# A change to a kernel

A Trainium2 kernel in raw Bass. Each change is traced through the code before it is run; then its result is given, and at the end why.

## The inputs

From the reference program:

~~~python
kernel_name = 'mk_xattn_ffn_d2_seqx_r8_a1cca8'
~~~

The reference program's inputs, by name, type and shape:

~~~text
x: float32 [16, 128, 128]
ctx_1024: float32 [16, 128, 128]
mask_BxS2_if1: int32 [16, 128]
L0_xattn_Wq: float32 [128, 128]
L0_xattn_bq: float32 [128]
L0_xattn_Wk: float32 [128, 128]
L0_xattn_bk: float32 [128]
L0_xattn_Wv: float32 [128, 128]
L0_xattn_bv: float32 [128]
L0_xattn_Wo: float32 [128, 128]
L0_xattn_bo: float32 [128]
L0_ffn_norm_weight: float32 [128]
L0_ffn_gate_w: float32 [8, 128]
L0_ffn_w1: float32 [8, 256, 128]
L0_ffn_b1: float32 [8, 256]
L0_ffn_w2: float32 [8, 128, 256]
L0_ffn_b2: float32 [8, 128]
L1_xattn_Wq: float32 [128, 128]
L1_xattn_Wk: float32 [128, 128]
L1_xattn_Wv: float32 [128, 128]
L1_xattn_Wo: float32 [128, 128]
L1_ffn_w_gate: float32 [512, 128]
L1_ffn_w_up: float32 [512, 128]
L1_ffn_w_down: float32 [128, 512]
~~~

## The kernel

This version passes the check below. Parts that the changes do not touch are left out, as marked.

~~~python
from contextlib import ExitStack
from dataclasses import dataclass
from typing import Callable
import concourse.bass as bass
from concourse import mybir
ALU = mybir.AluOpType
ACT = mybir.ActivationFunctionType
AX_X = mybir.AxisListType.X
F32 = mybir.dt.float32
BF16 = mybir.dt.bfloat16
I32 = mybir.dt.int32
U32 = mybir.dt.uint32
P = 128
B = 16
T = B * P
D = 128
# ... lines 17 to 20 left out
G = 4
NG = B // G
GT = G * P
E = 8
HID = 256
M = HID // P
F = 512
# ... lines 28 to 32 left out
MAGIC = 1.5 * 2.0 ** 23
# ... lines 34 to 45 left out
def wait(eng, sem, value):
    if isinstance(value, int) and value <= 0:
        return
    eng.wait_ge(sem, value)
def exists(b):
    return not isinstance(b, int) or 0 <= b < B
# ... lines 52 to 55 left out
def batch_of(x_all, b):
    return x_all[:, bass.ds(b, 1), :].rearrange("p b d -> p (b d)")
# ... lines 58 to 66 left out
        self.eng, self.sem, self.base, self.n = eng, sem, base, 0
    def step(self, ins):
        self.n += 1
        ins.then_inc(self.sem, 1)
# ... lines 71 to 120 left out
class Queries:
    def __init__(self, nc, ctx, c):
        def sb(name, shape, dt):
            return ctx.enter_context(nc.sbuf_tensor("q1_" + name, shape, dt))
        def sem(name):
            return ctx.enter_context(nc.semaphore("q1_" + name))
        self.c = c
        self.full, self.rest = sb("full", [P, GT], F32), sb("rest", [P, GT], F32)
# ... lines 129 to 131 left out
        self.st_ready, self.stats_step, self.xn_ready, self.turned, self.xt_ready = (
            sem("st_ready"), sem("stats_step"), sem("xn_ready"), sem("turned"), sem("xt_ready"))
# ... lines 134 to 138 left out
    def stats(self, dve, g, batches=range(G)):
        for j in batches:
            dve.bn_stats(self.st[:, j, :], batch_of(self.c["x"], g * G + j)).then_inc(self.st_ready, 1)
# ... lines 142 to 144 left out
    def root(self, pool, g):
        wait(pool, self.stats_step, g * (STAT_STEPS + 1) + STAT_STEPS)
        pool.tensor_tensor(self.rstd[:], self.vareps[:], self.c["half"][:, 0:G], ALU.pow).then_inc(self.stats_step, 1)
    def normalise(self, dve, g, batches=range(G)):
        wait(dve, self.stats_step, (g + 1) * (STAT_STEPS + 1))
        for j in batches:
            dve.tensor_scalar(self.xn[:, j, :], batch_of(self.c["x"], g * G + j), self.mean[:, j:j + 1],
                              self.rstd[:, j:j + 1], ALU.subtract, ALU.mult).then_inc(self.xn_ready, 1)
    def normalise_group(self, pool, g):
# ... lines 154 to 159 left out
        pool.tensor_tensor(self.xn[:], self.xn[:], spread(self.rstd), ALU.mult).then_inc(self.xn_ready, G - 1)
    def turn(self, pe, g, bank):
        wait(pe, self.xn_ready, (g + 1) * G)
        for j in range(G):
            last = pe.transpose(bank[:, j * P:(j + 1) * P], self.xn[:, j, :], self.c["ident"][:])
        last.then_inc(self.turned, 1)
    def copy_turned(self, act, g, bank):
        wait(act, self.turned, g + 1)
        act.activation(self.xn_t[:], bank, ACT.Copy).then_inc(self.xt_ready, 1)
    def project(self, pe, g, bank):
        wait(pe, self.xt_ready, g + 1)
# ... lines 171 to 175 left out
    def leave(self, pool, g):
        wait(pool, self.copied, 2 * (g + 1))
        pool.tensor_tensor(self.rest[:], self.full[:], self.parts(g)[:, 0, :], ALU.subtract).then_inc(self.rest_ready, 1)
    def split(self, dve, g):
        wait(dve, self.rest_ready, g + 1)
        dve.tensor_copy(self.parts(g)[:, 1, :], self.rest[:]).then_inc(self.split_step, 1)
# ... lines 182 to 184 left out
    def store_part(self, eng, g, n, signal):
        wait(eng, self.split_step, 2 * (g + 1))
# ... lines 187 to 191 left out
class Tokens:
    STEPS = STAT_STEPS + 3
    def __init__(self, nc, ctx, c):
        def sb(name, shape):
            return ctx.enter_context(nc.sbuf_tensor("tok_" + name, shape, F32))
# ... lines 197 to 199 left out
        self.stats_step, self.tk_ready = (
            ctx.enter_context(nc.semaphore("tok_" + n)) for n in ("stats_step", "tk_ready"))
# ... lines 202 to 205 left out
    def square(self, dve, g, stages=(0, 1)):
        cols, vareps = bass.ds(g * G, G), self.c["vareps"]
        for stage in stages:
            dve.wait_ge(self.stats_step, g * self.STEPS + STAT_STEPS + stage)
            if stage == 0:
                dve.tensor_scalar(self.tmp[:, cols], vareps[:, cols], -EPS_LN, None, ALU.add).then_inc(self.stats_step, 1)
            else:
                dve.scalar_tensor_tensor(out=vareps[:, bass.ds(g * G + B, G)], in0=vareps[:, cols], scalar=EPS_RMS,
                                         in1=self.tmp[:, cols], op0=ALU.mult, op1=ALU.add).then_inc(self.stats_step, 1)
    def root(self, pool, g):
        def both(tile):
            return tile[:].rearrange("p (n b) -> p n b", n=2)[:, :, bass.ds(g * G, G)]
        wait(pool, self.stats_step, g * self.STEPS + STAT_STEPS + 2)
        pool.tensor_tensor(both(self.c["rstd"]), both(self.c["vareps"]), self.c["half"][:, 0:2 * G]
                           .rearrange("p (n b) -> p n b", n=2), ALU.pow).then_inc(self.stats_step, 1)
    def normalise(self, dve, g, batches=range(G)):
        wait(dve, self.stats_step, (g + 1) * self.STEPS)
        for j in batches:
            b = g * G + j
            dve.tensor_scalar(batch_of(self.tk, b), batch_of(self.c["x"], b), self.c["mean"][:, bass.ds(b, 1)],
                              self.c["rstd"][:, bass.ds(b + B, 1)], ALU.subtract, ALU.mult).then_inc(self.tk_ready, 1)
# ... lines 227 to 237 left out
    def scales(self, dve):
        dve.tensor_scalar(self.x_scl[:], self.c["rstd"][:, 0:B], 1.0, None, ALU.add).then_inc(self.tk_ready, 1)
        dve.scalar_tensor_tensor(out=self.x_off[:], in0=self.c["mean"][:], scalar=-1.0,
                                 in1=self.c["rstd"][:, 0:B], op0=ALU.mult, op1=ALU.mult).then_inc(self.tk_ready, 1)
# ... lines 242 to 248 left out
class Inputs:
    STEPS = 5
    def __init__(self, nc, ctx, c):
        def sb(name, shape):
            return ctx.enter_context(nc.sbuf_tensor("in_" + name, shape, F32))
# ... lines 254 to 257 left out
        self.stats_step, self.xh_ready, self.scale_step = (
            ctx.enter_context(nc.semaphore("in_" + n)) for n in ("stats_step", "xh_ready", "scale_step"))
# ... lines 260 to 264 left out
    def root(self, pool, g):
        wait(pool, self.stats_step, g * (STAT_STEPS + 1) + STAT_STEPS)
        pool.tensor_tensor(self.of_group(self.c["rstd"], g), self.of_group(self.c["vareps"], g), self.c["half"][:, 0:G],
                           ALU.pow).then_inc(self.stats_step, 1)
    def normalise(self, dve, g, batches=range(G)):
        wait(dve, self.stats_step, (g + 1) * (STAT_STEPS + 1))
        for j in batches:
            b = g * G + j
            dve.tensor_scalar(batch_of(self.xh, b), batch_of(self.c["x"], b), self.c["mean"][:, bass.ds(b, 1)],
                              self.c["rstd"][:, bass.ds(b, 1)], ALU.subtract, ALU.mult).then_inc(self.xh_ready, 1)
    def scales(self, dve, g, stages=(0, 1, 2)):
        x_max, scl, inv, gate_scl, up_scl = (self.of_group(tile, g) for tile in
                                             (self.max, self.scl, self.inv, self.gate_scl, self.up_scl))
        ch = Chain(dve, self.scale_step, g * self.STEPS)
        for stage in stages:
            ch.n = stage
            if stage == 0:
                wait(dve, self.xh_ready, (g + 1) * G)
                ch.step(dve.tensor_reduce(x_max, self.xh[:, bass.ds(g * G, G), :], AX_X, ALU.max,
                                          apply_absolute_value=True))
            elif stage == 1:
                ch.settle()
                ch.step(dve.tensor_scalar(scl, x_max, 1e-5, 1.0 / 127.0, ALU.max, ALU.mult))
            else:
                ch.settle()
                ch.step(dve.reciprocal(inv, scl))
                ch.step(dve.tensor_scalar(gate_scl, scl, self.c["w_scale"][:, 0:1], None, ALU.mult))
                ch.step(dve.tensor_scalar(up_scl, scl, self.c["w_scale"][:, 1:2], None, ALU.mult))
                assert ch.n == self.STEPS
    def round(self, act, g, batches=range(G)):
        wait(act, self.scale_step, (g + 1) * self.STEPS)
        for j in batches:
            act.activation(batch_of(self.c["xr"], g * G + j), batch_of(self.xh, g * G + j), ACT.Identity,
                           bias=self.c["magic"][:, 0:1], scale=self.inv[:, bass.ds(g * G + j, 1)])\
               .then_inc(self.c["fma_ready"], 1)
# ... lines 300 to 308 left out
def main_kernel(nc, t):
    with ExitStack() as ctx:
        def sb(name, shape, dt):
            return ctx.enter_context(nc.sbuf_tensor(name, shape, dt))
        c = {
# ... lines 314 to 325 left out
            "ffn_wq": sb("ffn_wq", [P, 3, F], BF16),
# ... lines 327 to 332 left out
            "weights_in": ctx.enter_context(nc.semaphore("weights_in")),
            "fma_ready": ctx.enter_context(nc.semaphore("fma_ready")),
            "warm_silu": sb("warm_silu", [P, 1], F32),
            "expert_in": [ctx.enter_context(nc.semaphore(f"expert_in{n}")) for n in range(2)],
            "late_stored": ctx.enter_context(nc.semaphore("late_stored")),
            "last_stored": ctx.enter_context(nc.semaphore("last_stored")),
            "parts": sb("parts", [P, 2 * NG, PARTS, GT], BF16),
            "parts_stored": ctx.enter_context(nc.semaphore("parts_stored")),
            "rows_in": [[ctx.enter_context(nc.semaphore(f"rows_in{layer}_{r}")) for r in range(SLOTS)]
# ... lines 342 to 346 left out
            "cleared": ctx.enter_context(nc.semaphore("cleared")),
            "rows_clear": ctx.enter_context(nc.semaphore("rows_clear")),
            "rows_set": ctx.enter_context(nc.semaphore("rows_set")),
            "late_in": ctx.enter_context(nc.semaphore("late_in")),
            "gate_in": ctx.enter_context(nc.semaphore("gate_in")),
            "xn_ready": ctx.enter_context(nc.semaphore("xn_ready")),
            "xt_ready": ctx.enter_context(nc.semaphore("xt_ready")),
            "copied": ctx.enter_context(nc.semaphore("copied")),
            "rest_ready": ctx.enter_context(nc.semaphore("rest_ready")),
            "third_ready": ctx.enter_context(nc.semaphore("third_ready")),
            "v_ready": [ctx.enter_context(nc.semaphore(f"v{layer}_ready")) for layer in range(2)],
            "max_done": [ctx.enter_context(nc.semaphore(f"max_done{layer}")) for layer in range(2)],
            "exp_done": [ctx.enter_context(nc.semaphore(f"exp_done{layer}")) for layer in range(2)],
            "pv_done": [ctx.enter_context(nc.semaphore(f"pv_done{layer}")) for layer in range(2)],
            "ot_ready": [ctx.enter_context(nc.semaphore(f"ot_ready{layer}")) for layer in range(2)],
            "x_ready": [ctx.enter_context(nc.semaphore(f"x_ready{layer}")) for layer in range(2)],
            "st_ready": [ctx.enter_context(nc.semaphore(f"st_ready{layer}")) for layer in range(2)],
            "shifted": [ctx.enter_context(nc.semaphore(f"shifted{layer}")) for layer in range(2)],
            "h_ready": ctx.enter_context(nc.semaphore("h_ready")),
            "y_read": ctx.enter_context(nc.semaphore("y_read")),
            "b_read": ctx.enter_context(nc.semaphore("b_read")),
            "quant_step": ctx.enter_context(nc.semaphore("quant_step")),
            "neg_laid": [ctx.enter_context(nc.semaphore(f"neg_laid{r}_")) for r in range(SLOTS)],
# ... lines 370 to 418 left out
def context(nc, t, c):
    x_all, ident, identb, upper = c["x"], c["ident"], c["identb"], c["upper"]
    attn_w, k_rows, q_rows, ctx_t, mean, rstd = (c["attn_w"], c["k_rows"], c["q_rows"], c["ctx_t"], c["mean"], c["rstd"])
    with ExitStack() as ph:
        def sb(name, shape, dt):
            return ph.enter_context(nc.sbuf_tensor(name, shape, dt))
        def sem(name):
            return ph.enter_context(nc.semaphore(name))
        N = len(UNITS)
        xn, xn_t = c["inputs"].xh, sb("xn_t", [P, NG, GT], F32)
        rest = sb("rest", [P, N, GT], F32)
# ... lines 430 to 433 left out
        ph.enter_context(nc.psum_tensor("ps_free", [P, 2, GT], F32))
        ps_x = ph.enter_context(nc.psum_tensor("ps_x", [P, 2, GT], F32))
        ps_p = ph.enter_context(nc.psum_tensor("ps_p", [P, 2, GT], F32))
        ps_v = ph.enter_context(nc.psum_tensor("ps_v", [P, 2, GT], F32))
# ... lines 438 to 444 left out
        xn_ready, t_done, xt_ready = c["xn_ready"], sem("t_done"), c["xt_ready"]
# ... lines 446 to 451 left out
        def load_ctx(eng, g):
            eng.dma_start(ctx_t[:, g * GT:(g + 1) * GT], t["ctx_t"][:, g * GT:(g + 1) * GT]).then_inc(ctx_in[g], 16)
        def load_w(eng, layer, m, signal):
            eng.dma_start(attn_w[:, layer, m, :], t[f"L{layer}_" + ("Wq", "Wk", "Wv", "Wo")[m]]).then_inc(signal, 16)
        def on_sync(sp):
# ... lines 457 to 460 left out
            for n, row in enumerate(("bv", "bo")):
                sp.dma_start(c["row_bias"][:, n, :], t[row].to_broadcast([P, D])).then_inc(row_in, 16)
# ... lines 463 to 478 left out
        def on_gpsimd(pool):
# ... lines 480 to 499 left out
            def root(n):
                a, b = roots[n]
                pool.wait_ge(stats_step, STAT_STEPS if n == 0 else 2 * STAT_STEPS + 1)
                pool.tensor_tensor(rstd[:, a:b], c["vareps"][:, a:b], c["half"][:, a:b], ALU.pow).then_inc(stats_step, 1)
            def third(n):
                pool.wait_ge(second_ready, split_before(n) + 1)
                pool.tensor_tensor(parts[:, n, 2], rest[:, n], parts[:, n, 1], ALU.subtract).then_inc(third_ready, 1)
# ... lines 507 to 519 left out
        def on_vector(dve):
            dve.memset(k_rows[:].rearrange("p s h t -> p (s h t)").bitcast(U32), 0).then_inc(rows_clear, 1)
            def measure(n):
                a, b = groups[n]
                dve.wait_ge(x_in[n], 16)
                for j in range(a, b):
                    dve.bn_stats(c["st"][:, j, :], x_all[:, j, :]).then_inc(stats_ready, 1)
# ... lines 527 to 535 left out
            def normalise(g):
                dve.wait_ge(stats_step, (1 if g == 0 else 2) * (STAT_STEPS + 1) + (g > 1))
                for b in range(g * G, (g + 1) * G):
                    dve.tensor_scalar(xn[:, b, :], x_all[:, b, :], mean[:, b:b + 1], rstd[:, b:b + 1],
                                      ALU.subtract, ALU.mult).then_inc(xn_ready, 1)
            def leave(n):
                bias = c["attn_bias"][:, 1:2] if UNITS[n][0] == "k" else c["attn_bias"][:, 0:1]
                dve.wait_ge(copied, n + 1)
                dve.scalar_tensor_tensor(out=rest[:, n], in0=ps_p[:, n % 2, :], scalar=bias, in1=parts[:, n, 0],
                                         op0=ALU.add, op1=ALU.subtract).then_inc(rest_ready, 1)
# ... lines 546 to 552 left out
            dve.tensor_copy(parts[:, FAST, 1], rest[:, FAST]).then_inc(fast_split, 1)
            dve.wait_ge(fast_split, 1)
            dve.tensor_tensor(parts[:, FAST, 2], rest[:, FAST], parts[:, FAST, 1], ALU.subtract).then_inc(fast_split, 1)
            dve.wait_ge(mask_in, 16)
            dve.tensor_scalar(mask_b[:], mask_i[:], 0, MASKED, ALU.is_equal, ALU.mult).then_inc(mask_ready, 1)
# ... lines 558 to 569 left out
        def on_tensor(pe):
            def turn(g):
                pe.wait_ge(xn_ready, (g + 1) * G)
                wait(pe, xt_ready, g - 1)
                for j in range(G):
                    last = pe.transpose(ps_x[:, g % 2, j * P:(j + 1) * P], xn[:, g * G + j, :], ident[:])
                last.then_inc(t_done, 1)
            def values(g):
                wait(pe, v_ready, g - 1)
                for j in range(G):
                    last = pe.matmul(ps_v[:, g % 2, j * D:(j + 1) * D], ctx_t[:, (g * G + j) * P:(g * G + j + 1) * P],
                                     attn_w[:, 0, 2, :], start=True, stop=True)
                last.then_inc(v_done, 1)
            for n, (kind, g) in enumerate(UNITS):
# ... lines 584 to 591 left out
                else:
# ... lines 593 to 598 left out
                    pe.wait_ge(xt_ready, g + 1)
# ... lines 600 to 603 left out
        def on_scalar(act):
            for n, (a, b) in enumerate(groups):
                act.dma_start(x_all[:, a:b], t["x"][a:b].rearrange("b s d -> s b d")).then_inc(x_in[n], 16)
# ... lines 607 to 613 left out
            def copy_turned(g):
                act.wait_ge(t_done, g + 1)
                act.activation(xn_t[:, g, :], ps_x[:, g % 2, :], ACT.Copy).then_inc(xt_ready, 1)
            def second(n):
                act.wait_ge(rest_ready, n + 1)
                act.activation(parts[:, n, 1], rest[:, n], ACT.Copy).then_inc(second_ready, 1)
# ... lines 620 to 636 left out
def attention(nc, t, c, layer):
    x_all, ident, identb, attn_w = c["x"], c["ident"], c["identb"], c["attn_w"]
    k_rows, q_rows, rows_in = c["k_rows"], c["q_rows"], c["rows_in"][layer]
    with ExitStack() as ph:
        def psum(name, shape, dt):
            return ph.enter_context(nc.psum_tensor(f"{name}{layer}", shape, dt))
        def sem(name):
            return ph.enter_context(nc.semaphore(f"{name}{layer}"))
        def head(q, j):
            return (q // 2) * PAIR + 2 * j + q % 2
# ... lines 647 to 668 left out
        ot_ready, ot_back, o_step = c["ot_ready"][layer], sem("ot_back"), sem("o_step")
        oot_done, oot_ready, y_done, y_copied, x_ready = (
            sem("oot_done"), sem("oot_ready"), sem("y_done"), sem("y_copied"), c["x_ready"][layer])
        st_ready, cleared = c["st_ready"][layer], c["cleared"]
        n_loads = 2 if layer == 0 else 3
        queries, last = c["q1"], NG - 1
        inputs = c["tokens"] if layer == 0 else c["inputs"]
# ... lines 676 to 729 left out
        def on_tensor(pe, beside):
# ... lines 731 to 758 left out
            def values(b, q):
                n, s = b * NQ + q, b % 2
                if q == 0:
                    wait(pe, vaug_ready, b + 1)
                    wait(pe, ot_ready, b)
# ... lines 764 to 767 left out
                for j in range(HQ):
                    pair = v_aug[:, s, head(q, j) // 2].rearrange("p a c -> p (a c)")
# ... lines 770 to 773 left out
            def turn_maxima(b):
                wait(pe, neg_step, 2 * b + 2)
                wait(pe, negt_ready, b)
                wait(pe, ot_ready, b - 2)
                pe.transpose(ps_n, upper_halves(b % 2, 0, P), identb[:]).then_inc(negt_done, 1)
            def output_read(b):
                if lent(b):
                    wait(pe, y_copied, b + 1)
                else:
                    wait(pe, x_ready, b + 1)
            def turn_back(b):
                wait(pe, ot_ready, b + 1)
# ... lines 786 to 797 left out
            if layer == 0:
# ... lines 799 to 801 left out
                pe.wait_ge(c["xt_ready"], NG)
# ... lines 803 to 805 left out
            else:
                pe.wait_ge(c["b_read"], NG)
                pe.wait_ge(queries.copied, 2 * last)
            for b in STEPS:
# ... lines 810 to 827 left out
                if layer == 1 and b == 2:
                    pe.wait_ge(queries.xt_ready, NG)
# ... lines 830 to 850 left out
        def on_vector(dve, beside):
# ... lines 852 to 855 left out
            def maxima(b, pair):
                wait(dve, scored, b * NQ + 2 * pair + 2)
# ... lines 858 to 868 left out
            def normalise_output(b):
# ... lines 870 to 874 left out
                dve.tensor_tensor(o[:, s, :].rearrange("p (h d) -> p h d", h=H), heads[:, :, 0:DK],
                                  inv[:, s, :].unsqueeze(2).to_broadcast([P, H, DK]), ALU.mult).then_inc(o_step, 1)
            def residual(b):
                wait(dve, y_done, b + 1)
                dve.tensor_tensor(batch_of(x_all, b), ps_y, batch_of(x_all, b), ALU.add).then_inc(x_ready, 1)
            def stats(b):
                wait(dve, x_ready, b + 1)
                dve.bn_stats(batch_of(c["st"], b), batch_of(x_all, b)).then_inc(st_ready, 1)
# ... lines 883 to 912 left out
        def on_scalar(act, beside):
# ... lines 914 to 918 left out
            def copy_sums(b):
                wait(act, pv_done, (b + 1) * NQ)
                act.activation(o_t[:, b % 2, :], ps_v, ACT.Copy).then_inc(ot_ready, 1)
# ... lines 922 to 929 left out
            def copy_projected(b):
                wait(act, y_done, b + 1)
                wait(act, x_ready, b - 1)
# ... lines 933 to 966 left out
        def on_gpsimd(pool, beside):
# ... lines 968 to 982 left out
            def add_projected(b):
                wait(pool, y_copied, b + 1)
                pool.tensor_tensor(batch_of(x_all, b), y[:, b % 2, :], batch_of(x_all, b), ALU.add).then_inc(x_ready, 1)
            for b in STEPS:
# ... lines 987 to 992 left out
                if exists(b - 2) and lent(b - 2):
# ... lines 994 to 997 left out
                if j == (2 if layer == 0 else 1):
                    inputs.root(pool, g)
                    wait(pool, inputs.stats_step, (g + 1) * (Tokens.STEPS if layer == 0 else STAT_STEPS + 1))
                if j == 3 and layer == 0:
                    inputs.normalise_group(pool, g)
                for q in selected[2:]:
                    if exists(b) and b < B - 1:
                        causal(b, q)
                if layer == 0 and b == 1:
                    pool.wait_ge(c["xn_ready"], B)
                    pool.tensor_tensor(x_all[:], x_all[:], c["row_bias"][:, 1, :].unsqueeze(1).to_broadcast([P, B, D]),
                                       ALU.add).then_inc(cleared, 1)
                    pool.wait_ge(cleared, 5)
                if layer == 1 and b == -1:
                    queries.root(pool, last)
                    queries.normalise_group(pool, last)
                if layer == 1 and b == 3:
                    queries.leave(pool, last)
# ... lines 1016 to 1018 left out
def experts(nc, t, c):
    x_all, ident = c["x"], c["ident"]
    attn_w, ctx_t, w1, w2, ffn_w = c["attn_w"], c["ctx_t"], c["w1"], c["w2"], c["ffn_w"]
    gate_w, norm_w, b1, b2 = c["gate_w"], c["norm_w"], c["b1"], c["b2"]
    with ExitStack() as ph:
        def sb(name, shape, dt):
            return ph.enter_context(nc.sbuf_tensor(name, shape, dt))
        def sem(name):
            return ph.enter_context(nc.semaphore(name))
        wtmp = c["inputs"].xh[:, 0:3 * FK, :].rearrange("p (m k) d -> p m (k d)", m=3)
# ... lines 1029 to 1034 left out
        k_full, k_parts = c["inputs"].xh[:].rearrange("p (g j) d -> p g (j d)", g=NG), c["parts"][:, 0:NG]
        k_rest = (q1.full[:], q1.rest[:], q1.xn[:].rearrange("p j d -> p (j d)"), q1.xn_t[:])
# ... lines 1037 to 1044 left out
        ps_q = ph.enter_context(nc.psum_tensor("ps_q", [P, GT], F32))
        ps_c = ph.enter_context(nc.psum_tensor("ps_c", [P, GT], F32))
        ps_h = ph.enter_context(nc.psum_tensor("ps_h", [P, 2, GT], F32))
        ps_y = ph.enter_context(nc.psum_tensor("ps_ym", [P, 2, GT], F32))
        ps_g = ph.enter_context(nc.psum_tensor("ps_g", [P, GT], F32))
        ps_b = ph.enter_context(nc.psum_tensor("ps_b", [P, GT], F32))
# ... lines 1051 to 1076 left out
        def on_gpsimd(pool):
            for b in range(B - 2, B + 2):
                yield
# ... lines 1080 to 1082 left out
            tokens.root(pool, NG - 1)
# ... lines 1084 to 1086 left out
            with pool.Fori(0, NG - 1) as g:
                queries.root(pool, g)
                queries.leave(pool, g)
            yield
        def on_vector(dve):
            for b in range(B - 2, B + 2):
                yield
# ... lines 1094 to 1097 left out
            tokens.normalise(dve, NG - 1)
            tokens.scales(dve)
            dve.wait_ge(tk_ready, B + 2)
            for b in range(B):
                dve.tensor_scalar(x_all[:, b, :], x_all[:, b, :], tokens.x_scl[:, b:b + 1], tokens.x_off[:, b:b + 1],
                                  ALU.mult, ALU.add).then_inc(x_added, 1)
# ... lines 1104 to 1109 left out
            for n, lg in enumerate((logits, second)):
# ... lines 1111 to 1114 left out
                ch.step(dve.tensor_tensor(score[:, n], eq[:, n], rank_b, ALU.mult))
# ... lines 1116 to 1120 left out
                if n == 0:
                    ch.step(dve.scalar_tensor_tensor(out=second[:], in0=sel[:, 0], scalar=-3e38, in1=logits[:],
                                                     op0=ALU.mult, op1=ALU.add))
# ... lines 1124 to 1126 left out
            ch.step(dve.tensor_scalar(den[:], ex[:], 1.0, None, ALU.add))
# ... lines 1128 to 1130 left out
            ch.step(dve.tensor_tensor(wt[:, 1, :], ex[:], wt[:, 0, :], ALU.mult))
            ch.settle()
            for n in range(2):
                ch.step(dve.tensor_tensor(sel[:, n], sel[:, n], wt[:, n, :].unsqueeze(2).to_broadcast([P, B, E]), ALU.mult))
            ch.settle()
            ch.step(dve.tensor_tensor(comb[:], sel[:, 0], sel[:, 1], ALU.add))
# ... lines 1137 to 1143 left out
            def group(g, first=False):
# ... lines 1145 to 1150 left out
                for e in range(E):
                    n = g * E + e
                    dve.wait_ge(y_done, n + 1)
                    for j in range(G):
                        wait(dve, y_read, (n - 1) * G + j + 1)
                        dve.scalar_tensor_tensor(out=batch_of(x_all, g * G + j), in0=ps_y[:, e % 2, j * D:(j + 1) * D],
                                                 scalar=c_g[:, j, e:e + 1], in1=batch_of(x_all, g * G + j),
                                                 op0=ALU.mult, op1=ALU.add).then_inc(y_read, 1)
                    if e == 3:
                        dve.wait_ge(b_done, g + 1)
                        dve.wait_ge(y_read, (n + 1) * G)
                        x_g = x_all[:, bass.ds(g * G, G), :]
                        dve.tensor_tensor(x_g, ps_b[:].rearrange("p (j d) -> p j d", j=G), x_g, ALU.add).then_inc(b_read, 1)
                        dve.wait_ge(b_read, g + 1)
                    if first and e == 2:
                        dve.wait_ge(c["weights_in"], 16 * 3)
                        for m in range(3):
                            dve.tensor_reduce(wsum[:, m:m + 1], ffn_w[:, m, :], AX_X, ALU.add,
                                              apply_absolute_value=True).then_inc(wsum_ready, 1)
                    if first and e == 5:
                        dve.wait_ge(sums_done, 1)
                        qs.step(dve.tensor_scalar(c["w_scale"][:], ps_b[:, 0:3], 1.0 / (D * F), 1e-5, ALU.mult, ALU.max))
                    if first and e >= E - NG:
                        split_keys(e - (E - NG))
                    if not first:
                        if e == 0:
                            queries.variance(dve, g - 1)
                        if e == 2:
                            queries.normalise(dve, g - 1)
# ... lines 1180 to 1186 left out
            for n in range(3):
                qs.step(dve.tensor_scalar(wtmp[:, n, :], ffn_w[:, n, :], winv[:, n:n + 1], 1.0, ALU.mult, ALU.min))
            qs.settle()
            qs.step(dve.tensor_scalar(wtmp, wtmp, -1.0, MAGIC, ALU.max, ALU.add))
            qs.settle()
            qs.step(dve.tensor_scalar(c["ffn_wq"][:], wtmp, -MAGIC, None, ALU.add))
            with dve.Fori(1, NG) as g:
                group(g)
            yield
        def on_tensor(pe):
            for b in range(B - 2, B + 2):
                yield
            def context_group(g):
                pe.matmul(ps_q[:], attn_w[:, 1, 1, :], ctx_t[:, g * GT:(g + 1) * GT], start=True, stop=True)\
                  .then_inc(k_done, 1)
                for j in range(G):
                    last = pe.matmul(ps_c[:, j * D:(j + 1) * D], ctx_t[:, (g * G + j) * P:(g * G + j + 1) * P],
                                     attn_w[:, 1, 2, :], start=True, stop=True)
                last.then_inc(v_done, 1)
            def turn_tokens(g):
                pe.wait_ge(tk_ready, (g + 1) * G)
                wait(pe, tok_ready, g - 1)
                for j in range(G):
                    last = pe.transpose(lent[g % 2][:, j * P:(j + 1) * P], tk[:, g * G + j, :], ident[:])
                last.then_inc(t_done, 1)
# ... lines 1212 to 1216 left out
            def turn_logits(g):
                pe.wait_ge(lg_ready, g + 1)
                for j in range(G):
                    b = g * G + j
                    last = pe.transpose(ps_g[:, b * E:(b + 1) * E], lg_t[:, g, j * P:(j + 1) * P], ident[0:E, 0:E])
                return last
# ... lines 1223 to 1228 left out
            def out(g, e):
# ... lines 1230 to 1232 left out
                for j in range(G):
                    for m in range(M):
                        last = pe.matmul(ps_y[:, e % 2, j * D:(j + 1) * D],
                                         hid[:, (e % 2) * M + m, j * P:(j + 1) * P], w2[:, e, m, :],
                                         start=(m == 0), stop=(m == M - 1))
                last.then_inc(y_done, 1)
            def turn_weights(g):
                pe.wait_ge(cg_ready, g + 1)
                wait(pe, ct_ready, g)
                for j in range(G):
                    last = pe.transpose(ps_c[0:E, j * P:(j + 1) * P], c_g[:, j, :], ident[:])
                last.then_inc(ct_done, 1)
            def bias(g):
                pe.wait_ge(ct_ready, g + 1)
                wait(pe, b_read, g)
                for j in range(G):
                    last = pe.matmul(ps_b[:, j * D:(j + 1) * D], c_t[:, j * P:(j + 1) * P], b2[:],
                                     start=True, stop=True)
                last.then_inc(b_done, 1)
            pe.wait_ge(c["max_done"][0], 2 * B)
            pe.wait_ge(c["exp_done"][0], NQ * B)
            pe.wait_ge(c["ot_ready"][0], B)
            pe.wait_ge(c["x_ready"][0], B)
# ... lines 1256 to 1267 left out
            for g in range(NG):
                last = turn_logits(g)
            last.then_inc(g_done, 1)
            def group(g, first=False):
                if not first:
                    hidden(g, 0)
                for e in range(E):
# ... lines 1275 to 1297 left out
                    if not first:
                        if e == 3:
                            queries.turn(pe, g - 1, ps_c[:])
# ... lines 1301 to 1306 left out
            with pe.Fori(1, NG) as g:
                group(g)
            yield
        def on_scalar(act):
            for b in range(B - 2, B + 2):
                yield
# ... lines 1313 to 1345 left out
            copy_context(0)
            act.wait_ge(diff_ex, 1)
            act.activation(ex[:], diff[:], ACT.Exp).then_inc(diff_ex, 1)
            def group(g, first=False):
                for e in range(E):
                    if not (first and e < 2):
                        activate(g, e)
                    if e == 2:
                        act.wait_ge(ct_done, g + 1)
                        wait(act, b_done, g)
                        act.activation(c_t[:], ps_c[0:E, :], ACT.Copy).then_inc(ct_ready, 1)
                    if first and 4 <= e < 4 + NG - 1:
                        copy_context(e - 3)
                    if not first:
                        if e == 4:
                            queries.copy_turned(act, g - 1, ps_c[:])
                        if e == 5:
                            queries.copy(act, g - 1, ps_q[:])
            group(0, first=True)
            with act.Fori(1, NG) as g:
                group(g)
            yield
        return Programs(on_sync, on_gpsimd, on_vector, on_tensor, on_scalar)
def ternary_ffn(nc, t, c):
    x_all, ident, inputs = c["x"], c["ident"], c["inputs"]
    with ExitStack() as ph:
        def sb(name, shape, dt):
            return ph.enter_context(nc.sbuf_tensor(name, shape, dt))
        def sem(name):
            return ph.enter_context(nc.semaphore(name))
        xr = c["xr"]
        magic = c["magic"]
        xq_t = sb("xq_t", [P, B, P], BF16)
        gate, gu, gr = sb("gate", [P, 2, F], F32), sb("gu", [P, 4, F], F32), sb("gr", [P, 2, F], F32)
        g_max = sb("g_max", [P, 4], F32)
# ... lines 1381 to 1392 stand in the diff
            sem("gu_done"), sem("gate_ready"), sem("gu_ready"), sem("scale_step_f"), sem("even_ready"), sem("odd_ready"), sem("gc_ready"))
# ... lines 1394 to 1417 stand in the diff
                pool.tensor_scalar(gr[:, 1, :], gr[:, 1, :], MAGIC + 127.0, MAGIC - 128.0, ALU.min, ALU.max).then_inc(odd_ready, 1)
            yield
        def on_vector(dve):
            def clamp_x(g):
                a, b = g * G, (g + 1) * G
# ... lines 1423 to 1439 stand in the diff
                if r % 2 == 0:
                    wait(dve, even_ready, b - 2)
                else:
                    wait(dve, odd_ready, b - 3)
                dve.scalar_tensor_tensor(out=gu[:, r, :], in0=ps_u[:, r % 2, :], scalar=inputs.up_scl[:, bass.ds(b, 1)],
                                         in1=gate[:, r % 2, :], op0=ALU.mult, op1=ALU.mult).then_inc(gu_ready, 1)
            def maximum(b, r):
                wait(dve, gu_ready, b + 1)
                dve.tensor_reduce(g_max[:, r:r + 1], gu[:, r, :], AX_X, ALU.max, apply_absolute_value=True)\
                   .then_inc(scale_step, 1)
            def scales(b, r):
                pair = slice(r - 1, r + 1)
                wait(dve, scale_step, b * 2)
                dve.tensor_scalar(g_scl[:, pair], g_max[:, pair], 1e-5, 1.0 / 127.0, ALU.max, ALU.mult)\
# ... lines 1454 to 1477 stand in the diff
            yield
            step(1, 1)
            yield
            step(2, 2)
# ... lines 1482 to 1501 stand in the diff
                wait(act, gu_ready, b - 1)
                act.activation(gate[:, s, :], ps_g[:, s, :], ACT.Silu, scale=inputs.gate_scl[:, bass.ds(b, 1)])\
                   .then_inc(gate_ready, 1)
            def round_gu(b, r):
                wait(act, scale_step, b * 2 + 4)
                wait(act, gt_done, b - 1)
                act.activation(gr[:, r % 2, :], gu[:, r, :], ACT.Identity, bias=magic[:, 0:1], scale=g_inv[:, r:r + 1])\
# ... lines 1509 to 1521 stand in the diff
            yield
            act.activation(c["warm_silu"][:], c["ones"][:, 0:1], ACT.Silu)
            step(0, 0)
# ... lines 1525 to 1535 stand in the diff
                pe.wait_ge(clamp_ready, g + 1)
# ... lines 1537 to 1548 stand in the diff
                pe.matmul(ps_g[:, s, :], x_b, c["ffn_wq"][:, 0, :], start=True, stop=True)
                pe.matmul(ps_u[:, s, :], x_b, c["ffn_wq"][:, 1, :], start=True, stop=True).then_inc(gu_done, 1)
            def turn(b, s):
                if s == 0:
                    wait(pe, even_ready, b + 2)
                else:
                    wait(pe, odd_ready, b + 1)
                wait(pe, gt_ready, b - 1)
                for k in range(FK):
                    last = pe.transpose(ps_t[:, s, k * P:(k + 1) * P], gr[:, s, k * P:(k + 1) * P], ident[:])
                last.then_inc(gt_done, 1)
            def down(b, s):
                if s == 0:
# ... lines 1562 to 1599 stand in the diff
                sp.wait_ge(out_ready, b + 1)
                sp.dma_start(t["out"][bass.ds(b, 1)].rearrange("b s d -> (b s) d"), batch_of(x_all, b))\
                  .then_inc(stored, 16)
            sp.wait_ge(stored, 16 * B)
        return Programs(on_sync, on_gpsimd, on_vector, on_tensor, on_scalar)
def kernel(x, ctx_1024, mask_BxS2_if1, L0_xattn_Wq, L0_xattn_bq, L0_xattn_Wk, L0_xattn_bk, L0_xattn_Wv,
           L0_xattn_bv, L0_xattn_Wo, L0_xattn_bo, L0_ffn_norm_weight, L0_ffn_gate_w, L0_ffn_w1, L0_ffn_b1,
           L0_ffn_w2, L0_ffn_b2, L1_xattn_Wq, L1_xattn_Wk, L1_xattn_Wv, L1_xattn_Wo, L1_ffn_w_gate,
           L1_ffn_w_up, L1_ffn_w_down):
    import numpy as np
    import concourse.bacc as bacc
    from concourse import mybir as mb
    from concourse.bass_utils import run_bass_kernel_spmd
    def by_dim(w):
        return np.reshape(np.swapaxes(np.reshape(w, (*w.shape[:-1], H, DK)), -1, -2), w.shape)
    a = {
        "x": x,
        "ctx_t": np.transpose(ctx_1024, (2, 0, 1)).reshape(D, T),
        "mask": mask_BxS2_if1,
        "L0_Wq": by_dim(np.transpose(L0_xattn_Wq)), "L0_Wk": by_dim(np.transpose(L0_xattn_Wk)),
        "L0_Wv": np.transpose(L0_xattn_Wv), "L0_Wo": np.transpose(L0_xattn_Wo),
        "L1_Wq": by_dim(L1_xattn_Wq), "L1_Wk": by_dim(L1_xattn_Wk), "L1_Wv": L1_xattn_Wv, "L1_Wo": L1_xattn_Wo,
        "bq": np.reshape(by_dim(L0_xattn_bq), (D, 1)), "bk": np.reshape(by_dim(L0_xattn_bk), (D, 1)),
        "bv": np.reshape(L0_xattn_bv, (1, D)), "bo": np.reshape(L0_xattn_bo, (1, D)),
        "norm_w": np.reshape(L0_ffn_norm_weight, (D, 1)),
        "gate_w": np.transpose(L0_ffn_gate_w),
        "w1": np.transpose(L0_ffn_w1, (2, 0, 1)),
        "b1": np.transpose(np.reshape(L0_ffn_b1, (E * M, P))),
        "w2": np.transpose(np.reshape(L0_ffn_w2, (E, D, M, P)), (3, 0, 2, 1)),
        "b2": L0_ffn_b2,
        "w_gate": np.transpose(L1_ffn_w_gate), "w_up": np.transpose(L1_ffn_w_up),
        "w_down": np.transpose(np.reshape(L1_ffn_w_down, (D, FK, P)), (2, 1, 0)),
    }
    nc = bacc.Bacc("TRN2", target_bir_lowering=False, num_devices=1)
    arrays, t = {}, {}
# ... lines 1635 to 1638 left out
    t["out"] = nc.dram_tensor("out", (B, P, D), mb.dt.float32, kind="ExternalOutput").ap()
    main_kernel(nc, t)
    return run_bass_kernel_spmd(nc, [arrays], core_ids=[0]).results[0]["out"]
~~~

## The check

Each version is built for the chip and then run in the instruction-level simulator with its race detector on. The run must end, and the outputs must be finite and agree with the reference within bounds. A version can fail by a data race, a semaphore race, a deadlock, NaN or inf, wrong values, a read of memory that it has not written, or a refusal by the build. The simulator fills memory that was never written with NaN and refuses most reads of bytes that still belong to an earlier tile. The race detector takes semaphore waits and drains, with what follows from them, as order. Queue order serves between TensorE's matmuls and transposes, except in the row-tile case below; on another engine it does not order a compute instruction's write after an earlier compute instruction's read, whatever the distance. It also counts as data races, when nothing orders them, two engines on one PSUM bank and 32-partition quadrant, reads included; two matmuls from different row tiles of one tiling mode into one bank and quadrant; and two Pool instructions in which different Q7 cores both read or both write the same 16 partitions, the cores being counted from each operand's start partition. A wait on an engine's compute instruction covers its earlier compute instructions. Most reads of SBUF or PSUM bytes last written under another tensor's name are refused, padding included.

## Change 1, to the kernel above

~~~diff
--- before.py
+++ after.py
@@ -1381,12 +1381,13 @@
         g_scl, g_inv, g_out = sb("g_scl", [P, 4], F32), sb("g_inv", [P, 4], F32), sb("g_out", [P, 4], F32)
         gq_t = sb("gq_t", [P, 2, F], BF16)
         ps_g = ph.enter_context(nc.psum_tensor("ps_gf", [P, 2, F], F32))
-        ps_d = ph.enter_context(nc.psum_tensor("ps_df", [P, 2, F], F32))
+        ps_td = ph.enter_context(nc.psum_tensor("ps_tdf", [P, 2, F], F32))
+        ps_d = ps_td[:, 0, 0:2 * D].rearrange("p (n d) -> p n d", n=2)
         ps_t = ph.enter_context(nc.psum_tensor("ps_tf", [P, 2, F], F32))
         ps_u = ph.enter_context(nc.psum_tensor("ps_uf", [P, 2, F], F32))
         fma_ready = c["fma_ready"]
         def turned(g):
-            return ps_u[:, 1, :] if g == 0 else ps_d[:, g % 2, :]
+            return ps_u[:, 1, :] if g == 0 else ps_td[:, 1, :]
         clamp_ready, xt_done, xt_ready = (
             sem("clamp_ready"), sem("xt_done_f"), sem("xt_ready_f"))
         gu_done, gate_ready, gu_ready, scale_step, even_ready, odd_ready, gc_ready = (
@@ -1394,24 +1395,19 @@
         gt_done, gt_ready, d_done, out_ready = sem("gt_done"), sem("gt_ready"), sem("d_done"), sem("out_ready")
         stored, out_scaled = sem("stored_f"), sem("out_scaled")
         BESIDE = 3
-        def rest(eng, step, head):
-            for h in range(BESIDE, 2 * G):
-                head(h)
-                step(h, h % 4)
-            with eng.Fori(2, B // 4) as i:
-                for j in range(4):
-                    step(i * 4 + j, j)
-            for h in range(B, B + 5):
-                step(h, h % 4)
+        LAST = B + 4
         def on_gpsimd(pool):
             for b in range(B - 2, B + 2):
                 yield
-            inputs.root(pool, NG - 1)
             w_down = c["w_scale"][:, 2:3].to_broadcast([P, 2])
             for pair in range(B // 2):
                 b, r = 2 * pair + 1, 2 * (pair % 2) + 1
+                if pair == 1:
+                    inputs.root(pool, NG - 1)
                 pool.wait_ge(scale_step, 2 * b + 2)
                 pool.tensor_tensor(g_out[:, r - 1:r + 1], g_scl[:, r - 1:r + 1], w_down, ALU.mult).then_inc(out_scaled, 2)
+                if b == B - 1:
+                    break
                 wait(pool, gt_done, b - 1)
                 pool.tensor_scalar(gr[:, 1, :], gu[:, r, :], g_inv[:, r:r + 1], MAGIC, ALU.mult, ALU.add).then_inc(odd_ready, 1)
                 pool.wait_ge(odd_ready, b)
@@ -1423,17 +1419,20 @@
                 dve.wait_ge(fma_ready, b)
                 dve.tensor_scalar(xr[:, a:b, :], xr[:, a:b, :], MAGIC + 127.0, MAGIC - 128.0, ALU.min, ALU.max)\
                    .then_inc(clamp_ready, 1)
-            def head(h):
+            def inputs_of_last(h):
                 if h == 3:
                     dve.wait_ge(c["st_ready"][1], B)
                     inputs.variance(dve, NG - 1)
+                if h == 5:
+                    inputs.normalise(dve, NG - 1)
+                if h == 6:
+                    inputs.scales(dve, NG - 1, (0,))
                     clamp_x(2)
-                if h == 4:
-                    inputs.normalise(dve, NG - 1)
-                if h == 5:
-                    inputs.scales(dve, NG - 1)
+                if h == 7:
+                    inputs.scales(dve, NG - 1, (1, 2))
+                if h == 8:
                     dve.wait_ge(inputs.scale_step, NG * inputs.STEPS)
-                if h == 6:
+                if h == 10:
                     clamp_x(NG - 1)
             def product(b, r):
                 wait(dve, gate_ready, b + 1)
@@ -1454,24 +1453,34 @@
                    .then_inc(scale_step, 1)
                 wait(dve, scale_step, b * 2 + 1)
                 dve.reciprocal(g_inv[:, pair], g_scl[:, pair]).then_inc(scale_step, 1)
+            def round_last(b, r):
+                wait(dve, scale_step, b * 2 + 2)
+                wait(dve, gt_done, b - 1)
+                dve.tensor_scalar(gr[:, 1, :], gu[:, r, :], g_inv[:, r:r + 1], MAGIC, ALU.mult, ALU.add).then_inc(odd_ready, 1)
+                wait(dve, odd_ready, b)
+                dve.tensor_scalar(gr[:, 1, :], gr[:, 1, :], MAGIC + 127.0, MAGIC - 128.0, ALU.min, ALU.max).then_inc(odd_ready, 1)
             def clamp_gu(b, s):
                 wait(dve, gt_ready, b + 1)
                 dve.tensor_scalar(gq_t[:, s, :], gq_t[:, s, :], 127.0, -128.0, ALU.min, ALU.max).then_inc(gc_ready, 2)
             def tail(b, r):
                 wait(dve, d_done, b + 1)
                 wait(dve, out_scaled, b + 2 - r % 2)
-                dve.scalar_tensor_tensor(out=batch_of(x_all, b), in0=ps_d[:, r % 2, 0:D], scalar=g_out[:, r:r + 1],
+                dve.scalar_tensor_tensor(out=batch_of(x_all, b), in0=ps_d[:, r % 2, :], scalar=g_out[:, r:r + 1],
                                          in1=batch_of(x_all, b), op0=ALU.mult, op1=ALU.add).then_inc(out_ready, 1)
             def step(h, r):
                 if exists(h - 1):
                     product(h - 1, (r - 1) % 4)
-                if exists(h - 4) and r % 2 == 0:
+                if exists(h - 4) and r % 2 == 0 and h != B:
                     clamp_gu(h - 4, r % 2)
                 if exists(h - 1):
                     maximum(h - 1, (r - 1) % 4)
+                if h == B:
+                    scales(h - 1, (r - 1) % 4)
+                    round_last(h - 1, (r - 1) % 4)
+                    clamp_gu(h - 4, r % 2)
                 if exists(h - 5):
                     tail(h - 5, (r - 5) % 4)
-                if exists(h - 1) and r % 2 == 0:
+                if exists(h - 1) and r % 2 == 0 and h != B:
                     scales(h - 1, (r - 1) % 4)
             clamp_x(0)
             yield
@@ -1482,20 +1491,25 @@
             clamp_x(1)
             yield
             yield
-            rest(dve, step, head)
+            for h in range(BESIDE, LAST + 1):
+                step(h, h % 4)
+                inputs_of_last(h)
             yield
         def on_scalar(act):
             def copy_x(g):
                 act.wait_ge(xt_done, g + 1)
                 act.activation(xq_t[:, g * G:(g + 1) * G, :].rearrange("p b s -> p (b s)"), turned(g),
                                ACT.Identity, bias=magic[:, 1:2]).then_inc(xt_ready, 1)
-            def head(h):
+            def inputs_of_last(h):
                 if h == 3:
-                    inputs.round(act, NG - 2)
-                if h == 4:
+                    copy_x(1)
+                if h in (4, 5):
+                    inputs.round(act, 2, ((0, 1), (2, 3))[h - 4])
+                if h == 7:
                     copy_x(2)
-                if h == 6:
-                    inputs.round(act, NG - 1)
+                if h in (8, 9):
+                    inputs.round(act, NG - 1, ((0, 1), (2, 3))[h - 8])
+                if h == 11:
                     copy_x(NG - 1)
             def silu(b, s):
                 wait(act, gu_done, b + 1)
@@ -1509,13 +1523,16 @@
                    .then_inc(even_ready, 2)
             def copy_gu(b, s):
                 wait(act, gt_done, b + 1)
+                wait(act, d_done, b - 1)
                 act.activation(gq_t[:, s, :], ps_t[:, s, :], ACT.Identity, bias=magic[:, 1:2]).then_inc(gt_ready, 1)
             def step(h, r):
+                if h == BESIDE:
+                    silu(h, r % 2)
                 if exists(h - 4):
                     copy_gu(h - 4, r % 2)
                 if exists(h - 3) and (r - 3) % 2 == 0:
                     round_gu(h - 3, (r - 3) % 4)
-                if exists(h):
+                if exists(h) and h != BESIDE:
                     silu(h, r % 2)
             yield
             copy_x(0)
@@ -1525,11 +1542,12 @@
             yield
             step(1, 1)
             inputs.round(act, 1, (2, 3))
-            yield
             step(2, 2)
-            copy_x(1)
-            yield
-            rest(act, step, head)
+            yield
+            yield
+            for h in range(BESIDE, LAST + 1):
+                step(h, h % 4)
+                inputs_of_last(h)
             yield
         def on_tensor(pe):
             def turn_x(g):
@@ -1537,12 +1555,6 @@
                 for j in range(G):
                     last = pe.transpose(turned(g)[:, j * P:(j + 1) * P], xr[:, g * G + j, :], ident[:])
                 last.then_inc(xt_done, 1)
-            def head(h):
-                if h == 4:
-                    turn_x(2)
-                    pe.wait_ge(xt_ready, 2)
-                if h == 2 * G - 1:
-                    pe.wait_ge(xt_ready, NG)
             def gate_and_up(b, s):
                 wait(pe, gu_ready, b - 1)
                 x_b = xq_t[:, bass.ds(b, 1), :].rearrange("p b s -> p (b s)")
@@ -1562,38 +1574,42 @@
                     wait(pe, gc_ready, b + 2)
                 else:
                     wait(pe, gt_ready, b + 1)
-                    wait(pe, out_ready, b - 1)
+                wait(pe, out_ready, b)
                 for k in range(FK):
-                    last = pe.matmul(ps_d[:, s, 0:D], gq_t[:, s, k * P:(k + 1) * P], c["ffn_wq"][:, 2, k * D:(k + 1) * D],
+                    last = pe.matmul(ps_d[:, s, :], gq_t[:, s, k * P:(k + 1) * P], c["ffn_wq"][:, 2, k * D:(k + 1) * D],
                                      start=(k == 0), stop=(k == FK - 1))
                 last.then_inc(d_done, 1)
             def step(h, r):
                 if exists(h):
+                    if h % G == 0:
+                        pe.wait_ge(xt_ready, h // G + 1)
                     gate_and_up(h, r % 2)
-                if isinstance(h, int) and h == 6:
+                if h == BESIDE:
+                    turn_x(1)
+                    pe.wait_ge(c["ot_ready"][1], B)
+                    pe.wait_ge(c["x_ready"][1], B)
+                if exists(h - 3):
+                    turn(h - 3, (r - 3) % 2)
+                if h == 7:
+                    turn_x(2)
+                if h == 11:
                     turn_x(NG - 1)
-                    pe.wait_ge(xt_ready, NG)
                 if exists(h - 5):
                     down(h - 5, (r - 5) % 2)
-                if exists(h - 3):
-                    turn(h - 3, (r - 3) % 2)
             yield
             pe.wait_ge(c["max_done"][1], 2 * B)
             pe.wait_ge(c["quant_step"], 7)
             turn_x(0)
             yield
-            pe.wait_ge(xt_ready, 1)
             step(0, 0)
             step(1, 1)
             yield
             step(2, 2)
+            yield
             pe.wait_ge(c["exp_done"][1], NQ * B)
-            turn_x(1)
-            yield
-            pe.wait_ge(c["ot_ready"][1], B)
-            pe.wait_ge(c["x_ready"][1], B)
-            yield
-            rest(pe, step, head)
+            yield
+            for h in range(BESIDE, LAST + 1):
+                step(h, h % 4)
             yield
         def on_sync(sp):
             with sp.Fori(0, B) as b:
~~~

### Trace

1. The diff, hunk by hunk.
- 1381: `ps_df` becomes `ps_tdf` (two banks). `ps_d` is now 256 columns of its bank 0, and `turned(g)` for g≥1 is always bank 1.
- 1394: `rest` goes, along with its `Fori` loops. `LAST` = 20. Pool `root` moves to pair 1, and Pool breaks at b = 15 after writing `g_out`.
- 1423: the DVE extras for group 3 move to h = 3, 5, 6, 7, 8 and 10.
- 1454: adds `round_last`. At h == 16, `scales`, `round_last` and `clamp_gu` run before `tail`.
- 1482: DVE loop unrolled. ACT extras are respaced at h = 3 to 11.
- 1509: `copy_gu` gains a `d_done` wait, and `silu(3)` comes first at h = 3.
- 1525: ACT yields move, and so does `copy_x(1)`.
- 1537: PE `head` goes.
- 1562: `down` waits `out_ready, b`, PE step is reordered, and the ot/x waits move inside h = 3.

2. Banks. Four two-bank tensors remain, so the PSUM total is unchanged at 8. `down(b)` writes the bank that `tail(b-1)` reads. `wait(pe, out_ready, b)` means tails 0..b-1 are complete: `down(1)` needs 1 and `down(15)` needs 15. `tail(b)` waits `d_done, b + 1`, and `down(b+1)` cannot start before that tail ends. Both halves start accumulation with `start=(k == 0)`, but the groups never interleave. This closes.

3. Is bank 1 of `ps_td` rewritten before it is copied? `turn_x(1)` is at PE h=3 and `turn_x(2)` at h=7, after `pe.wait_ge(xt_ready, 2)` at h=4. `turn_x(3)` is at h=11, after the wait for 3 at h=8. `turned(0)` is `ps_u[:, 1, :]`, and step(0,0) waits `xt_ready` 1 before step(1,1) writes it. For attention's banks, `turn_x(1)` still follows the `exp_done` wait, and `turn(0)` still follows the ot/x waits. The new `gate_and_up(3)` uses `ps_g` and `ps_u` bank 1, already used by b=1. This closes.

4. Yields. PE keeps five before its loop, as do ACT and DVE. ACT's `silu(2)` now comes one advance earlier and waits `gu_done` 3 from PE's step(2,2) in the same advance. `silu(0)` already had that relation with step(0,0). How attention places the advances is left out, and no printed line shows a cycle.

5. Deadlock over group 3? DVE `variance` at h=3 feeds Pool `root` after pair 0, which needs `scale_step` 4 (from h=2) and no `gt_done`. `normalise` is at h=5, `scales` at h=6 and 7. ACT rounds at h=8 and 9, giving `fma_ready` 16. `clamp_x(3)` is at h=10, PE `turn_x(3)` at h=11, ACT `copy_x(3)` at h=11, and the PE wait for `xt_ready` 4 is at h=12. For group 2, ACT rounds at h=4 and 5, DVE clamps at h=6, PE turns at h=7, and ACT copies at h=7 after `round_gu(4)`. All go forward.

6. `gq_t`: `copy_gu(b)` rewrites slot b%2, read by `down(b-2)`. `wait(act, d_done, b - 1)` covers that. For b=11 it needs 10, which `down(9)` gives at PE h=14. This closes.

7. `odd_ready` now has two incrementers. Pool gives 2 per pair for b=1..13, total 14. DVE gives 15 and 16. `round_last` first waits `gt_done` 14, which is `turn(13)`, and that waits `odd_ready` 14. So no DVE increment can meet a Pool or PE wait for 14 or less. The DVE wait for 15 is met by its own first op, and `turn(15)` waits 16. No semaphore race here.

8. Can DVE h=16 hang? `round_last` needs `turn(13)` at PE h=16. That comes ahead of `down(11)` and needs `gt_ready` 12 from ACT `copy_gu(11)` at h=15, whose `gt_done` 12 and `d_done` 10 come from PE h=14. `clamp_gu(12)` needs `copy_gu(12)`, which waits `gt_done` 13 and `d_done` 11, both from PE h=15. `tail(11)` needs `down(11)`, which waits `out_ready` 11 from `tail(10)` at h=15. No cycle.

9. `g_scl` and `g_inv` at the early `scales(15, 3)`, slots 2:4. Pool's read of `g_scl` for b=11 gave `out_scaled` 12, awaited by `tail(10)` at h=15 (10+2-0=12). `g_inv` slot 3 was read by Pool before `odd_ready` 12, awaited in `product(15)`. Slot 2 was read by ACT `round_gu(10)` before `even_ready` 12, awaited in `product(14)`. `scale_step` goes 30, 31, 32 as waited. These close.

10. `g_out`: does Pool overwrite a slot that a tail still needs? Pool writes `g_out[:, r - 1:r + 1]` after `pool.wait_ge(scale_step, 2 * b + 2)`.
Middle trip, b=7: the wait is 16, raised by DVE `scales(7)` at h=8. In step(8, 0), `tail(3)` comes before `scales(7)`. A wait on a DVE instruction covers earlier DVE ones, so the reads of slots 2 and 3 by tails 2 and 3 are ordered before Pool's write.
Last trip, b=15: Pool writes slots 2:4 after `scale_step` 32. In step(16, 0) the order is `product(15)`, `maximum(15)`, `scales(15, 3)`, `round_last(15, 3)`, `clamp_gu(12, 0)`, and only then `tail(11, 3)`. That tail reads `scalar=g_out[:, r:r + 1]` with r = (0-5)%4 = 3. The semaphore reaches 32 inside `scales`, ahead of the tail.

11. Does another wait order Pool's last write after `tail(11)`? Pool's preceding waits are `scale_step` 28, `gt_done` 12 and `odd_ready` 13. `gt_done` 12 is `turn(11)`, which does not depend on `tail(11)`. After `scale_step` 32, the `tensor_tensor` comes directly; the `gt_done` wait in the loop comes after it, and `break` skips it anyway. In the other direction, `tail(11)` waits `out_scaled` 11+2-1 = 12, met by Pool's b=11 write, so it does not wait for the b=15 write (16). The read and the write of `g_out` column 3 are unordered both ways. In time, DVE still has two rounding ops and waits for PE and ACT before the tail, so Pool probably writes first and batch 11 would take batch 15's scale.

12. Remaining places. Tail 10 reads slot 2 at h=15, before `scales(15)`, so it is covered. Tails 14 and 15 wait `out_scaled` 16, after the last write. `gr[:, 1, :]` passes from Pool to DVE through `gt_done` 14. `ps_d[:, s, :]` is a 128-column fp32 slice, legal for PE output and DVE input.

13. Forecast: the first fault is a data race on `g_out[:, 3:4]`, between Pool's write for b=15 and DVE's read in `tail(11)`. It is unordered on every schedule. Wrong values for batch 11 would follow, but the race detector should meet the race first.

Verdict before the run: it fails with a data race (chance of passing: 4 in 100).

### Result

The version failed with a data race.

~~~text
RaceCondition: Single-core race (core 0)
READ(g_out) without proper synchronization with prior op WRITE(g_out) which is Pool instruction #196, but this READ is only synchronized with Pool instructions through #195.
Prior Instruction I-752 :  PL TensorTensor out=[dt.float32@g_out_set+2:[[4, 128], [1, 2]]] in=[dt.float32@g_scl_set+2:[[4, 128], [1, 2]], dt.float32@w_scale_set+2:[[3, 128], [0, 2]]] op=AluOpType.mult  update:S[out_scaled]+=2
Current Instruction I-2127 : DVE TensorScalarPtr wait:S[out_scaled]>=12 out=[dt.float32@x_all_set+1408:[[2048, 128], [1, 128]]] in=[dt.float32@ps_tdf_set+128:[[1024, 128], [1, 128]], dt.float32@g_out_set+3:[[4, 128], [1, 1]], dt.float32@x_all_set+1408:[[2048, 128], [1, 128]]] op0=AluOpType.mult reverse0=False op1=AluOpType.add reverse1=False apply_transpose=False is_tensor_scalar_addr=False is_scalar_tensor_tensor=True is_tensor_tensor_scan=False negate_second_output=False  update:S[out_ready]++1
~~~

## Trying a fix

Steps 10 and 11 found this: Pool #196 is the `g_out` write for b=15, and I-2127 is `tail(11)`, which waits `out_scaled>=12` and is synchronized with Pool only through #195. Pool must wait for `out_ready` 12, which keeps the early `scales` and `round_last` in place.

~~~diff
--- before.py
+++ after.py
@@ -1406,4 +1406,6 @@
                     inputs.root(pool, NG - 1)
                 pool.wait_ge(scale_step, 2 * b + 2)
+                if b == B - 1:
+                    pool.wait_ge(out_ready, B - 4)
                 pool.tensor_tensor(g_out[:, r - 1:r + 1], g_scl[:, r - 1:r + 1], w_down, ALU.mult).then_inc(out_scaled, 2)
                 if b == B - 1:
~~~

`out_ready` 12 means tails 0 to 11 have completed, so the last write follows both reads of slots 2 and 3. No cycle: `tail(11)` needs only `out_scaled` 12, and tails 12 and 13 need 14; only tails 14 and 15 need 16. The increment to 13 follows `down(12)`, which itself waits for `out_ready` 12, so the new wait should not race. A hidden second fault is the remaining risk. Chance of passing: 88 in 100.

The patched version passed the check.

The run confirms that the patched version passes, race detector included; it was not run on a chip. The patch cures the fault: `out_ready` 12 is exactly the end of the last tail that reads the old columns. It gives up the overlap of Pool's last `g_out` write with DVE's rounding of batch 15 and `tail(11)`. Putting `tail` ahead of `scales` at h = 16 would also mend it, but takes back that reordering.

## Why change 1 failed

The rule is the stated check: semaphore waits and drains, with what follows from them, give order, and a wait on an engine's compute instruction covers that engine's earlier compute instructions, but not its later ones.

In the passing kernel `step` ran `tail(h - 5)` before `scales(h - 1)` for h = 16 too. Pool's wait for the scales therefore covered the tail, and no wait of its own was needed for `g_out`.

On a chip. The fault would be exposed as well: the Trainium skill's architecture page says engines run in parallel and synchronise only through semaphores. If Pool writes first, batch 11 is scaled by batch 15's factor (not run).

The trace in hindsight. The forecast was right, and steps 10 and 11 decided it. The result settles step 11's doubt about timing for the simulator, where Pool's write was indeed the prior operation. The wrong batch 11 values of step 13 were not shown by the run. Step 4 rested partly on left-out lines, namely how attention places the advances; the patched version keeps those yields and ends its run, so no hang came from them in the simulator.

To carry over. When a step is reordered so that the instruction releasing another engine's overwrite moves ahead of the last read of the old value, check whether that reader's place in the queue was the only thing protecting a reused slot. Run the special-cased trip with real slot numbers.
